# A change to a kernel

A Trainium2 kernel in Tile for eight cores. Each change is traced through the code before it is run; then its result is given, and at the end why.

## The inputs

From the reference program:

~~~python
kernel_name = 'mk_flamingo_gated_d1_seqx_r2_c3399b'
~~~

The reference program's inputs, by name, type and shape, before any split over the cores:

~~~text
x: bfloat16 [4, 1024, 1024]
ctx_2048: bfloat16 [4, 1024, 1024]
g_xattn: bfloat16 [1]
g_ffn: bfloat16 [1]
L0_xattn_Wq: bfloat16 [1024, 1024]
L0_xattn_bq: bfloat16 [1024]
L0_xattn_Wk: bfloat16 [1024, 1024]
L0_xattn_bk: bfloat16 [1024]
L0_xattn_Wv: bfloat16 [1024, 1024]
L0_xattn_bv: bfloat16 [1024]
L0_xattn_Wo: bfloat16 [1024, 1024]
L0_xattn_bo: bfloat16 [1024]
L0_ffn_w_gate: bfloat16 [1024, 64]
L0_ffn_w_shared_up: bfloat16 [1024, 512]
L0_ffn_w_shared_down: bfloat16 [256, 1024]
L0_ffn_w_up: bfloat16 [64, 1024, 256]
L0_ffn_w_down: bfloat16 [64, 128, 1024]
~~~

## The kernel

This version passes the check below.

~~~python
from contextlib import ExitStack
import numpy as np
import ml_dtypes
import concourse.tile as tile
from concourse import mybir, bass
from concourse.mybir import DependencyInfo, DependencyClass, DependencyReason
from concourse.libnrt import PhysicalAddress, get_dma_mask_from_physical, logical_to_physical_core_id
from concourse.kernels.custom_comms.operand import DstId, remote_transfer
GROUPS = [list(range(8))]
F16 = mybir.dt.float16
BF = mybir.dt.bfloat16
F32 = mybir.dt.float32
I32 = mybir.dt.int32
U32 = mybir.dt.uint32
ACT = mybir.ActivationFunctionType
ALU = mybir.AluOpType
AX = mybir.AxisListType
CAP = 512.0
NX = 2
XL = 4
NA = (1, 1)
def input_shard_spec():
    s = (None, ("core_b", "hbm"), None)
    w = (("core_a", "core_b", "hbm"), None)
    e = (("core_b", "hbm"), None, None)
    return {"x": s, "ctx_2048": s, "L0_xattn_Wq": w, "L0_xattn_Wv": w, "L0_xattn_Wo": w,
            "L0_ffn_w_up": e, "L0_ffn_w_down": e}
def sends(tc, cc, sem, items):
    for arm in tc.SwitchCoreId([mybir.EngineType.Pool], n=128):
        r = arm.logical % 8
        base = arm.logical - r
        ps = arm.pa.phys
        for dst_rank, src, dst in items(r):
            pd = logical_to_physical_core_id(base + dst_rank, arm.node_id_4, trn_type="TRN2")
            pa = PhysicalAddress.from_phys(pd)
            m = get_dma_mask_from_physical(ps, pd)
            cc.remote_dma_fused([remote_transfer(dst_ids=[DstId(rid=pa.rid, pnc=pa.pnc)], dma_engine_mask=m,
                                                 remote_sem=sem.sem, src=src, dst=dst)])
def kernel(tc, ins, outs):
    nc = tc.nc
    nc.allow_low_precision(reason="fp16 activations").__enter__()
    nc.allow_non_contiguous_dma(reason="small").__enter__()
    V, S, G, P = nc.vector, nc.scalar, nc.gpsimd, nc.tensor
    out = outs[0]
    pid = nc.partition_id()
    SQ = nc.sync
    f16 = np.float16
    eye = np.eye(128, dtype=np.float32)
    c16 = np.zeros((128, 128 + 128 + 128 + 16 + 8 * 128 + 8 + 128), f16)
    c16[:, 0:128] = eye
    c16[:, 128:256] = np.triu(np.ones((128, 128)), 1)
    c16[:, 256:384] = 1.0
    c16[:, 384:400] = np.arange(16)[None]
    pp_, lo_ = np.arange(128)[:, None], np.arange(128)[None]
    for a in range(8):
        c16[:, 400 + a * 128:400 + (a + 1) * 128] = ((lo_ // 16 == a) & (lo_ % 16 == pp_ // 8))
    c16[:, 1424:1432] = (np.arange(8)[None] == pp_ % 8)
    for rq in range(4):
        for b in range(2):
            c16[:, 1432 + (rq * 2 + b) * 16:1432 + (rq * 2 + b) * 16 + 16] = (rq * 256 + pp_ * 2 + b + 1)
    t_io = nc.inline_tensor(np.broadcast_to(np.repeat(np.arange(16), 128)[None], (128, 2048)).astype(f16), name="t_io")
    t_c16 = nc.inline_tensor(c16, name="t_c16")
    t_idbf = nc.inline_tensor(eye.astype(ml_dtypes.bfloat16), name="t_idbf")
    cf = (1025 + np.arange(128, dtype=np.float32))[:, None].copy()
    t_cf = nc.inline_tensor(cf, name="t_cf")
    qm = np.zeros((8, 64, 8, 16), f16)
    km = np.zeros((9, 64, 8, 16), f16)
    for j in range(8):
        qm[j, :, j, :] = 60000.0
        km[j] = -60000.0
        km[j, :, j, :] = 0.0
    km[8] = 64.0
    t_qm = nc.inline_tensor(qm.reshape(8, 64, 128), name="t_qm")
    t_km = nc.inline_tensor(km.reshape(9, 64, 128), name="t_km")
    fl = np.zeros((8, 2), np.float32)
    fl[4:, 0] = 1.0
    fl[:4, 1] = 1.0
    t_fl = nc.inline_tensor(fl, name="t_fl")
    vd = nc.dram_tensor("vd", [512, 1024], F16)
    rec = [nc.dram_tensor(f"rec{h}", [8, 256, 1024], BF) for h in range(2)]
    xD = [nc.dram_tensor(f"xD{h}", [1024, 1024], F16) for h in range(2)]
    partD = nc.dram_tensor("partD", [3, 128, 2048], F16)
    acc = [[nc.dram_tensor(f"acc{h}{a}", [1024 + 128, 1024], F16) for a in range(NA[h])] for h in range(2)]
    st = ExitStack()
    with st:
        cst = st.enter_context(tc.sbuf_pool(name="cst", bufs=1))
        ps = st.enter_context(tc.psum_pool(name="ps", bufs=1))
        stg = cst.tile([128, 8192], F16, name="stg")
        big = cst.tile([128, 4 * 8192], BF, name="big")
        mine = [cst.tile([128, 8, 32], F32, name=f"mine{h}") for h in range(2)]
        RTs = [cst.tile([128, 8, 2, 16], F32, name=f"RTs{h}") for h in range(2)]
        idbf = cst.tile([128, 128], BF, name="idbf")
        SQ.dma_start(out=idbf[:], in_=t_idbf[:])
        last = {}
        k16 = cst.tile([128, 1560], F16, name="k16")
        id16, tri, ones, iota = k16[:, 0:128], k16[:, 128:256], k16[:, 256:384], k16[:, 384:400]
        selA = k16[:, 400:1424].rearrange("p (a l) -> p a l", a=8)
        diag = k16[:, 1424:1432]
        tkr = k16[:, 1432:1560]
        kf = cst.tile([128, 1], F32, name="kf")
        def mm():
            return ps.tile([128, 512], F32, name="pm", tag="mm", bufs=2)
        ev = [0]
        def evac(o, i):
            ev[0] += 1
            if ev[0] % 2:
                V.tensor_copy(o, i)
            else:
                S.copy(o, i)
        rt = st.enter_context(tc.sbuf_pool(name="rt", bufs=1))
        x2 = [cst.tile([128, 2, 1024], F32, name=f"x2{h}") for h in range(2)]
        xn2T = [cst.tile([128, 8, 256], F16, name=f"xn2T{h}") for h in range(2)]
        st.enter_context(tc.manual_schedule(engines={mybir.EngineType.SP}))
        with tc.collective(replica_groups=GROUPS, shared_outs=[big[:]] + [m[:] for m in mine] + [partD[:]] +
                           [t[:] for t in xD] + [t[:] for t in rec], sems=16) as cc:
            sm_w, sm_rt, sm_x, sm_p, sm_o = cc.sems[0:4], cc.sems[4:6], cc.sems[6:8], cc.sems[8:10], cc.sems[10:12]
            pa = ExitStack()
            qkv = pa.enter_context(tc.sbuf_pool(name="qkv", bufs=1, reuse_waits="tile"))
            pj = pa.enter_context(tc.sbuf_pool(name="pj", bufs=1, reuse_waits="tile"))
            V2 = qkv.tile([128, 64, 128], F16, name="V2")
            Qa = qkv.tile([128, 64, 128], F16, name="Qa")
            Ka = qkv.tile([128, 64, 128], F16, name="Ka")
            V2f, Qaf, Kaf = [t[:].rearrange("p r m -> p (r m)").bitcast(BF) for t in (V2, Qa, Ka)]
            wns = [Qaf[:, i * 1024:(i + 1) * 1024] for i in range(4)]
            wkn = [V2f[:, i * 1024:(i + 1) * 1024] for i in range(8)]
            wown = [Qaf[:, (4 + i) * 1024:(5 + i) * 1024] for i in range(4)]
            xn2 = [pj.tile([128, 2, 1024], F16, name=f"xn2{h}") for h in range(2)]
            ct = [stg[:, 0:2048].bitcast(BF).rearrange("p (b c) -> p b c", b=2), xn2[0][:].bitcast(BF)]
            xt = [stg[:, 2048:4096].bitcast(BF).rearrange("p (b c) -> p b c", b=2), xn2[1][:].bitcast(BF)]
            cT = [stg[:, 4096 + h * 2048:6144 + h * 2048].bitcast(BF).rearrange("p (c t) -> p c t", c=8) for h in range(2)]
            xg2 = cst.tile([128, 1024], F16, name="xg2")
            xgb = [stg[:, 0:1024], stg[:, 1024:2048], xg2[:]]
            yb = [stg[:, (2 + i) * 1024:(3 + i) * 1024] for i in range(2)]
            xgTb = [stg[:, (4 + i) * 1024:(5 + i) * 1024].rearrange("p (c t) -> p c t", c=8) for i in range(2)]
            bvo = pj.tile([128, 2, 1024], BF, name="bvo")
            bvb, bob = bvo[:, 0], bvo[:, 1]
            nat = pj.tile([128, 2, 1024], F16, name="nat")
            natn = [0]
            def natb():
                natn[0] += 1
                return nat[:, natn[0] % 2]
            wsu = [nat[:].rearrange("p b c -> p (b c)").bitcast(BF).rearrange("p (c e) -> p c e", c=4),
                   bvo[:].rearrange("p b c -> p (b c)").rearrange("p (c e) -> p c e", c=4)]
            wsdf = stg[:, 6144:8192].bitcast(BF)
            wsd = wsdf.rearrange("p (c e) -> p c e", c=2)
            wx = [(wsu[0].rearrange("p c e -> p (c e)"), bvb), (wsdf, bob)]
            qn = pid // 4
            def load_in(t, name, h):
                SQ.dma_start(out=t, in_=ins[name][bass.ds(qn + 2 * h, 1)].rearrange("n (p b) c -> p (n b) c", b=2))
            names = ("L0_xattn_Wk", "L0_xattn_Wv", "L0_xattn_Wq", "L0_xattn_Wo")
            bqk = cst.tile([16, 128], BF, name="bqk")
            SQ.dma_start(out=bqk[0:8], in_=ins["L0_xattn_bq"][:].rearrange("(o p) -> o p", p=128))
            SQ.dma_start(out=bqk[8:16], in_=ins["L0_xattn_bk"][:].rearrange("(o p) -> o p", p=128))
            SQ.dma_start(out=wkn[0], in_=ins[names[0]][0:128])
            load_in(ct[0], "ctx_2048", 0)
            SQ.dma_start(out=wns[1], in_=ins[names[1]][:])
            for i in range(1, 8):
                SQ.dma_start(out=wkn[i], in_=ins[names[0]][i * 128:i * 128 + 128])
                if i == 3:
                    SQ.dma_start(out=wns[2], in_=ins[names[2]][:])
            load_in(ct[1], "ctx_2048", 1)
            load_in(xt[0], "x", 0)
            SQ.dma_start(out=k16[:], in_=t_c16[:])
            SQ.dma_start(out=wns[3], in_=ins[names[3]][:])
            def wtr(dst, src, eng=None):
                tt = ps.tile([128, 8, 128], BF, name="tt", tag="tr", bufs=2)
                for c in range(8):
                    P.transpose(tt[:, c], src[:, c * 128:c * 128 + 128], idbf[:])
                (evac if eng is None else V.tensor_copy)(dst, tt[:].rearrange("p c o -> p (c o)"))
            def wshare(i):
                wtr(wown[i], wns[i], V)
                dst = big[:, i * 8192:(i + 1) * 8192].rearrange("p (r f) -> p r f", r=8)
                cc.remote_dma_broadcast_einops(dst, wown[i], remote_sem=sm_w[i], repeat="R p f -> S p R f")
                cc.wait_inc(sm_w[i], 16, acquire=[dst])
            wv = [big[:, i * 8192:(i + 1) * 8192].rearrange("p (o c m) -> p o c m", o=8, c=8) for i in range(4)]
            gtmp = cst.tile([128, 2], BF, name="gtmp")
            SQ.dma_start(out=gtmp[:, 0:1], in_=ins["g_xattn"][:].unsqueeze(0).to_broadcast([128, 1]))
            SQ.dma_start(out=gtmp[:, 1:2], in_=ins["g_ffn"][:].unsqueeze(0).to_broadcast([128, 1]))
            SQ.dma_start(out=bvb, in_=ins["L0_xattn_bv"][:].unsqueeze(0).to_broadcast([128, 1024]))
            SQ.dma_start(out=Ka[64:73], in_=t_km[:])
            SQ.dma_start(out=bob, in_=ins["L0_xattn_bo"][:].unsqueeze(0).to_broadcast([128, 1024]))
            tg = cst.tile([128, 2], F32, name="tg")
            S.preload_act_table_set("natural_log_exp_and_others")
            V.tensor_scalar(tg[:], gtmp[:], 40.0, None, op0=ALU.min)
            S.activation(tg[:], tg[:], ACT.Exp, scale=2.0)
            V.tensor_scalar(tg[:], tg[:], 1.0, None, op0=ALU.add)
            V.reciprocal(tg[:], tg[:])
            V.tensor_scalar(tg[:], tg[:], -2.0, 1.0, op0=ALU.mult, op1=ALU.add)
            bqkf = cst.tile([128, 2, 8], F32, name="bqkf")
            def bias_t():
                bp = ps.tile([128, 16], BF, name="bp", tag="tr", bufs=2)
                P.transpose(bp[:], bqk[:], idbf[0:16, 0:16])
                V.tensor_copy(bqkf[:].rearrange("p a o -> p (a o)"), bp[:])
            def behind(inst, prev):
                i = inst.ins
                p = prev.ins
                tc.add_manual_dep(i, p.name, DependencyInfo(DependencyClass.NoSync, DependencyReason.DATA))
            def layernorm(xin, xout, pool, after=None):
                stt = pool.tile([128, 2, 6], F32, name="stt", tag="stt", bufs=2)
                mv = pool.tile([128, 2], F32, name="mv", tag="mv", bufs=2)
                for h in range(2):
                    bi = V.bn_stats(stt[:, h], xin[:, h * 512:h * 512 + 512])
                    if after is not None:
                        behind(bi, after)
                V.bn_aggr(mv[:], stt[:])
                rs = pool.tile([128, 1], F32, name="rs", tag="rs", bufs=2)
                V.tensor_scalar(rs[:], mv[:, 1:2], 1e-5, None, op0=ALU.add)
                S.activation(rs[:], rs[:], ACT.Ln)
                S.activation(rs[:], rs[:], ACT.Exp, scale=-0.5)
                V.tensor_scalar(xout, xin, mv[:, 0:1], rs[:], op0=ALU.subtract, op1=ALU.mult)
            xT = [None, None]
            def prep_c(h):
                for b in range(2):
                    t2 = ps.tile([128, 8, 128], BF, name="t2", tag="tr", bufs=2)
                    for c in range(8):
                        P.transpose(t2[:, c], ct[h][:, b, c * 128:c * 128 + 128], idbf[:])
                    evac(cT[h][:, :, b * 128:b * 128 + 128], t2[:])
            def prep_x(h):
                xT[h] = pj.tile([128, 8, 256], F16, name="xTh", tag="xaT", bufs=2)
                for b in range(2):
                    xn = natb()
                    layernorm(xt[h][:, b], xn, pj, last["qk"])
                    yield
                    t1 = ps.tile([128, 8, 128], F16, name="t1", tag="tr", bufs=2)
                    for c in range(8):
                        P.transpose(t1[:, c], xn[:, c * 128:c * 128 + 128], id16)
                    evac(xT[h][:, :, b * 128:b * 128 + 128], t1[:])
                for b in range(2):
                    V.scalar_tensor_tensor(x2[h][:, b], bob, tg[:, 0:1], xt[h][:, b], op0=ALU.mult, op1=ALU.add)
            def proj_qk(dst, W, src, bi, lo, n, pre=None):
                for oc in range(8):
                    if pre:
                        pre(oc)
                    pm = mm()
                    for c in range(8):
                        P.matmul(pm[:, 0:n], W[:, oc, c], src[:, c], start=c == 0, stop=c == 7)
                    for od in range(2):
                        o = dst[0:64].rearrange("p r (t h) -> p (r t) h", h=16)[:, lo:lo + n, 2 * oc + od]
                        i = pm[od * 64:od * 64 + 64, 0:n]
                        bb = bqkf[od * 64:od * 64 + 64, bi, oc:oc + 1]
                        if od:
                            S.activation(o, i, ACT.Identity, bias=bb)
                        else:
                            last["qk"] = V.tensor_scalar(o, i, bb, None, op0=ALU.add)
                    yield
            def proj(h):
                yield from proj_k(h)
                yield from proj_v(h)
                yield from proj_q(h)
            def proj_k(h, pre=None):
                yield from proj_qk(Ka, wv[0], cT[h], 1, h * 256, 256, pre)
            def proj_v(h):
                for b2 in range(2):
                    b = 2 * h + b2
                    vs = natb()
                    for hf in range(2):
                        pm = mm()
                        for c in range(8):
                            P.matmul(pm[:], cT[h][:, c, b2 * 128:b2 * 128 + 128], wv[1][:, hf * 4:hf * 4 + 4, c, :], start=c == 0, stop=c == 7)
                        V.tensor_tensor(vs[:, hf * 512:hf * 512 + 512], pm[:], bvb[:, hf * 512:hf * 512 + 512], op=ALU.add)
                        yield
                    SQ.dma_start(out=vd[b * 128:b * 128 + 128, :], in_=vs)
                    SQ.dma_start(out=V2[:, b * 16:b * 16 + 16, 0:64],
                                 in_=vd[b * 128:b * 128 + 128, :].rearrange("n (g d) -> (n g) d", d=64).rearrange("(r p) d -> p r d", p=128))
            def proj_q(h):
                yield from proj_qk(Qa, wv[2], xT[h][:], 0, h * 256, 256)
            def zero():
                zt = pj.tile([128, 256], F16, name="zt", tag="zt", bufs=1)
                V.tensor_scalar(zt[:], k16[:, 0:256], 1e9, None, op0=ALU.is_gt)
                for h in range(2):
                    for i in range(9):
                        for a in acc[h]:
                            SQ.dma_start(out=a[i * 128:i * 128 + 128, :].rearrange("p (a c) -> p a c", a=4), in_=zt[:].unsqueeze(1).to_broadcast([128, 4, 256]))
                            yield
            aTs = []
            def attn_max(h):
                for b in range(2):
                    g0 = h * 32 + b * 16
                    nmax = pj.tile([128, 16], F32, name="nmax", tag="nmax", bufs=2)
                    for q in range(4):
                        pm = ps.tile([128, 4, 128], F32, name="psc", tag="sc", bufs=2)
                        for j in range(4):
                            g = g0 + q * 4 + j
                            P.matmul(pm[:, j], Qa[0:72, g], Ka[0:72, g], start=True, stop=True)
                        V.tensor_reduce(nmax[:, q * 4:q * 4 + 4], pm[:], axis=AX.X, op=ALU.max, negate=True)
                        yield
                    nm16 = pj.tile([128, 16], F16, name="nm16", tag="nm16", bufs=2)
                    V.tensor_scalar(nm16[:], nmax[:], 1.0 / 64, None, op0=ALU.mult)
                    tm = ps.tile([16, 128], F16, name="tm", tag="tr", bufs=2)
                    P.transpose(tm[:], nm16[:], id16)
                    nmT = pj.tile([16, 128], F16, name="nmT", tag="nmT", bufs=2)
                    V.tensor_copy(nmT[:], tm[:])
                    SQ.dma_start(out=Qa[72:73, g0:g0 + 16, :], in_=nmT[:])
            def attn(h):
                aT = pj.tile([128, 8, 256], F16, name="aT", tag="xaT", bufs=2)
                aTs.append(aT)
                def scores(q):
                    pm = ps.tile([128, 4, 128], F32, name="psc", tag="sc", bufs=2)
                    for j in range(4):
                        g = h * 32 + q * 4 + j
                        P.matmul(pm[:, j], Ka[0:73, g], Qa[0:73, g], start=True, stop=True)
                    pt = pj.tile([128, 4, 128], F16, name="pt", tag="pt", bufs=2)
                    S.activation(pt[:], pm[:], ACT.Exp)
                    return pt
                def values(q, pt):
                    pv = ps.tile([128, 4, 128], F32, name="pv", tag="pv", bufs=2)
                    for j in range(4):
                        g = h * 32 + q * 4 + j
                        P.matmul(pv[:, j], V2[:, g], pt[:, j], start=True, stop=True)
                    rl = pj.tile([64, 512], F32, name="rl", tag="rl", bufs=2)
                    S.activation(rl[:], pv[64:128].rearrange("p j m -> p (j m)"), ACT.Ln)
                    S.activation(rl[:], rl[:], ACT.Exp, scale=-1.0)
                    for od in range(2):
                        a = pv[0:64].rearrange("p j (t h) -> p (j t) h", h=16)[:, :, od::2].rearrange("p n h -> p h n")
                        r_ = rl[:].rearrange("p (n h) -> p n h", h=16)[:, :, od::2].rearrange("p n h -> p h n")
                        V.tensor_tensor(aT[od * 64:od * 64 + 64, :, q * 32:q * 32 + 32], a, r_, op=ALU.mult)
                pt = scores(0)
                for q in range(8):
                    nx = scores(q + 1) if q < 7 else None
                    yield
                    values(q, pt)
                    pt = nx
                    yield
            def wo_ln2(h):
                aT = aTs[h]
                for b in range(2):
                    for hf in range(2):
                        pm = mm()
                        for c in range(8):
                            P.matmul(pm[:], aT[:, c, b * 128:b * 128 + 128], wv[3][:, hf * 4:hf * 4 + 4, c, :], start=c == 0, stop=c == 7)
                        sl = x2[h][:, b, hf * 512:hf * 512 + 512]
                        V.scalar_tensor_tensor(sl, pm[:], tg[:, 0:1], sl, op0=ALU.mult, op1=ALU.add)
                        yield
                    layernorm(x2[h][:, b], xn2[h][:, b], cst)
                    t1 = ps.tile([128, 8, 128], F16, name="t1", tag="tr", bufs=2)
                    for c in range(8):
                        P.transpose(t1[:, c], xn2[h][:, b, c * 128:c * 128 + 128], id16)
                    evac(xn2T[h][:, :, b * 128:b * 128 + 128], t1[:])
                    yield
            def gate(h):
                for b in range(2):
                    pg = ps.tile([128, 64], F32, name="pg", tag="sc", bufs=2)
                    for c in range(8):
                        P.matmul(pg[:], xn2T[h][:, c, b * 128:b * 128 + 128], wg[:, c], start=c == 0, stop=c == 7)
                    s = cst.tile([128, 64], F32, name="s", tag="s", bufs=2)
                    V.tensor_scalar(s[:], pg[:], -80.0, None, op0=ALU.max)
                    S.activation(s[:], s[:], ACT.Exp, scale=-1.0)
                    V.tensor_scalar(s[:], s[:], 1.0, None, op0=ALU.add)
                    V.reciprocal(s[:], s[:])
                    m8 = cst.tile([128, 8], F32, name="m8", tag="m8", bufs=2)
                    V.max(m8[:], s[:])
                    sm = cst.tile([128, 1], F32, name="sm", tag="sm", bufs=2)
                    V.tensor_reduce(sm[:], m8[:, 0:6], axis=AX.X, op=ALU.add)
                    V.reciprocal(sm[:], sm[:])
                    V.memset(m8[:, 6:8], -1.0)
                    rp = cst.tile([128, 64], F32, name="rp", tag="rp", bufs=2)
                    V.match_replace(rp[:], m8[:], s[:], -2.0)
                    V.tensor_scalar(rp[:], rp[:], 0.0, None, op0=ALU.is_lt)
                    V.tensor_scalar(s[:], s[:], sm[:], 1e-30, op0=ALU.mult, op1=ALU.max)
                    for s2 in range(2):
                        V.tensor_tensor(RTs[h][:, s2 * 4:s2 * 4 + 4, b, :], s[:].rearrange("p (q e) -> p q e", q=4),
                                        rp[:].rearrange("p (q e) -> p q e", q=4), op=ALU.mult)
            qr = pid % 4
            base = [cst.tile([128, 16], F32, name=f"base{h}") for h in range(2)]
            def exchange(h):
                cc.remote_dma_broadcast_einops(mine[h][:], RTs[h][:].rearrange("p s b e -> p s (b e)"), remote_sem=sm_rt[h],
                                               rearrange="R p S f -> S p R f")
                cc.wait_inc(sm_rt[h], 16, acquire=[mine[h][:]])
                SQ.dma_start(out=xD[h][bass.ds(qr * 256, 256), :].rearrange("(p b) c -> p (b c)", b=2), in_=xn2[h][:].rearrange("p b c -> p (b c)"))
                def items(r):
                    dst = xD[h][(r % 4) * 256:(r % 4) * 256 + 256, :].rearrange("(p b) c -> p (b c)", b=2)
                    return [(r ^ k, xn2[h][:].rearrange("p b c -> p (b c)"), dst) for k in (1, 2, 3)]
                sends(tc, cc, sm_x[h], items)
                cc.wait_inc(sm_x[h], 48, acquire=[xD[h][:]])
            def swiglu(o, g, v, n):
                e1 = rt.tile([128, 256], F32, name="e1", tag="e1", bufs=2)
                e = e1[:, 0:n]
                V.tensor_scalar(e, g, -80.0, None, op0=ALU.max)
                S.activation(e, e, ACT.Exp, scale=-1.0)
                S.activation(e, e, ACT.Ln, bias=1.0)
                S.activation(e, e, ACT.Exp, scale=-1.0)
                V.tensor_tensor(e, e, g, op=ALU.mult)
                V.tensor_tensor(o, e, v, op=ALU.mult)
            def shared(h):
                hT = cst.tile([128, 2, 256], F16, name="hT", tag="hT", bufs=1)
                for k in range(2):
                    pm = mm()
                    for y in range(2):
                        for c in range(8):
                            P.matmul(pm[:, y * 256:y * 256 + 256], wsu[c // 4][:, c % 4, (y * 2 + k) * 128:(y * 2 + k) * 128 + 128], xn2T[h][:, c, :], start=c == 0, stop=c == 7)
                    swiglu(hT[:, k], pm[:, 256:512], pm[:, 0:256], 256)
                    yield
                for b in range(2):
                    for hf in range(2):
                        pm = mm()
                        for k in range(2):
                            P.matmul(pm[:], hT[:, k, b * 128:b * 128 + 128], wsd[:, k, hf * 512:hf * 512 + 512], start=k == 0, stop=k == 1)
                        sl = x2[h][:, b, hf * 512:hf * 512 + 512]
                        V.scalar_tensor_tensor(sl, pm[:], tg[:, 1:2], sl, op0=ALU.mult, op1=ALU.add)
                        yield
            RR = [None, None]
            def route(h):
                T = {}
                m3 = mine[h][:]
                mq = rt.tile([128, 4, 2, 16], F32, name="mq", tag="mq", bufs=1)
                mqf = mq[:].rearrange("p r b e -> p r (b e)")
                V.tensor_scalar(mqf, m3[:, 0:4], flg[:, 1:2], None, op0=ALU.mult)
                V.scalar_tensor_tensor(mqf, m3[:, 4:8], flg[:, 0:1], mqf, op0=ALU.mult, op1=ALU.add)
                mk = rt.tile([128, 4, 2, 16], F16, name="mk", tag="mk", bufs=1)
                V.tensor_scalar(mk[:], mq[:], 0.0, None, op0=ALU.is_gt)
                ma = rt.tile([128, 8, 2, 16], F16, name="ma", tag="ma", bufs=1)
                V.tensor_scalar(ma[:].rearrange("p r b e -> p r (b e)"), m3, 0.0, None, op0=ALU.is_gt)
                yield
                pc = ps.tile([128, 16, 16], F32, name="pc", tag="sc", bufs=2)
                P.matmul(pc[:].rearrange("p k e -> p (k e)"), ones, ma[:].rearrange("p r b e -> p (r b e)"), start=True, stop=True)
                cl = rt.tile([128, 2, 16], F32, name="cl", tag="cl", bufs=1)
                for q in range(2):
                    V.tensor_reduce(cl[:, q], pc[:, q * 8:q * 8 + 8].rearrange("p k e -> p e k"), axis=AX.X, op=ALU.add)
                if h == 0:
                    V.tensor_tensor(base[1][:], cl[:, 0], cl[:, 1], op=ALU.add)
                bs = rt.tile([128, 16], F32, name="bs", tag="bs", bufs=1)
                V.scalar_tensor_tensor(bs[:], cl[:, 0], flg[:, 0:1], base[h][:], op0=ALU.mult, op1=ALU.add)
                nq = rt.tile([128, 16], F32, name="nq", tag="nq", bufs=1)
                V.tensor_scalar(nq[:], cl[:, 0], flg[:, 1:2], None, op0=ALU.mult)
                V.scalar_tensor_tensor(nq[:], cl[:, 1], flg[:, 0:1], nq[:], op0=ALU.mult, op1=ALU.add)
                ms = rt.tile([128, 4, 16], F16, name="ms", tag="ms", bufs=1)
                V.tensor_tensor(ms[:], mk[:, :, 0], mk[:, :, 1], op=ALU.add)
                pp = ps.tile([128, 4, 16], F32, name="pp", tag="sc", bufs=2)
                P.matmul(pp[:], tri, ms[:], start=True, stop=False)
                for j in range(1, 4):
                    P.matmul(pp[:, j:4], ones, ms[:, 0:4 - j], start=False, stop=j == 3)
                pos = rt.tile([128, 4, 2, 16], F32, name="pos", tag="pos", bufs=1)
                V.tensor_copy(pos[:, :, 0], pp[:])
                V.tensor_tensor(pos[:, :, 1], pp[:], mk[:, :, 0], op=ALU.add)
                ok = rt.tile([128, 8, 16], F32, name="ok", tag="ok", bufs=1)
                w16 = rt.tile([128, 8, 16], F16, name="w16", tag="w16", bufs=1)
                posv = pos[:].rearrange("p r b e -> p (r b) e")
                V.tensor_tensor(ok[:], posv, bs[:].unsqueeze(1).to_broadcast([128, 8, 16]), op=ALU.add)
                V.scalar_tensor_tensor(w16[:].rearrange("p k e -> p (k e)"), ok[:].rearrange("p k e -> p (k e)"), CAP,
                                       mq[:].rearrange("p r b e -> p (r b e)"), op0=ALU.is_lt, op1=ALU.mult)
                p1 = rt.tile([128, 128], F32, name="p1", tag="p1", bufs=1)
                V.scalar_tensor_tensor(p1[:], pos[:].rearrange("p r b e -> p (r b e)"), 1.0, mk[:].rearrange("p r b e -> p (r b e)"),
                                       op0=ALU.add, op1=ALU.mult)
                pi = rt.tile([128, 128], I32, name="pi", tag="pi", bufs=1)
                V.tensor_scalar(pi[:], p1[:], -1.0, None, op0=ALU.add)
                ai = rt.tile([128, 128], I32, name="ai", tag="ai", bufs=1)
                bi = rt.tile([128, 128], I32, name="bi", tag="bi", bufs=1)
                V.tensor_scalar(ai[:], pi[:], 4, None, op0=ALU.arith_shift_right)
                V.tensor_scalar(bi[:], pi[:], 15, None, op0=ALU.bitwise_and)
                af = rt.tile([128, 128], F16, name="af", tag="af", bufs=1)
                bf_ = rt.tile([128, 128], F16, name="bf_", tag="bf_", bufs=1)
                V.tensor_copy(af[:], ai[:])
                V.tensor_copy(bf_[:], bi[:])
                afb = af[:].unsqueeze(1).to_broadcast([128, 16, 128])
                bfb = bf_[:].unsqueeze(1).to_broadcast([128, 16, 128])
                V.tensor_tensor(Bw, bf_[:].rearrange("p (m e) -> p m e", e=8).unsqueeze(1).to_broadcast([128, 16, 16, 8]),
                                iorep.rearrange("p a (m e) -> p a m e", e=8), op=ALU.is_equal)
                V.tensor_tensor(AV[:, 1], afb, iorep, op=ALU.is_equal)
                V.tensor_tensor(AV[:, 0], AV[:, 1], tkr.unsqueeze(1).to_broadcast([128, 16, 128]), op=ALU.mult)
                V.tensor_tensor(AV[:, 1], AV[:, 1], w16[:].rearrange("p k e -> p (k e)").unsqueeze(1).to_broadcast([128, 16, 128]), op=ALU.mult)
                yield
                LL = ps.tile([128, 2, 2, 2, 8], F32, name="LL", tag="sc", bufs=2)
                Lms = []
                for eg in range(2):
                    L = ps.tile([128, 2, 16, 8], F32, name="L", tag="pv", bufs=2)
                    for k in range(8):
                        o_ = k * 16 + eg * 8
                        P.matmul(L[:], Bh[:, (k * 2 + eg) * 128:(k * 2 + eg) * 128 + 128], AV[:, :, :, o_:o_ + 8], start=k == 0, stop=k == 7)
                    Lm = rt.tile([128, 2, 16, 8], F16, name="Lm", tag="Lm", bufs=2)
                    V.tensor_tensor(Lm[:].rearrange("p v a e -> p (v a) e"), L[:].rearrange("p v a e -> p (v a) e"),
                                    diag.unsqueeze(1).to_broadcast([128, 32, 8]), op=ALU.mult)
                    Lms.append(Lm)
                yield
                for eg in range(2):
                    for a in range(8):
                        P.matmul(LL[:, eg].rearrange("p v h e -> p (v h) e"), selA[:, a], Lms[eg][:, :, a::8, :].rearrange("p v h e -> p (v h) e"), start=a == 0, stop=a == 7)
                yield
                NT = 16 + NX
                f = rt.tile([128, 2, NT], F32, name="f", tag="f", bufs=2)
                for eg in range(2):
                    V.tensor_copy(f[:, :, eg * 8:eg * 8 + 8], LL[:, eg, :, 0, :])
                fo = rt.tile([128, 2, 16], F32, name="fo", tag="fo", bufs=1)
                for eg in range(2):
                    V.tensor_copy(fo[:, :, eg * 8:eg * 8 + 8], LL[:, eg, :, 1, :])
                xe = rt.tile([128, 16], F32, name="xe", tag="xe", bufs=1)
                V.tensor_scalar(xe[:], nq[:], 128.0, None, op0=ALU.is_gt)
                cs = rt.tile([128, 2, 16], F32, name="cs", tag="cs", bufs=1)
                V.tensor_copy(cs[:, 0], xe[:])
                cur = 0
                for d in (1, 2, 4, 8):
                    V.tensor_copy(cs[:, 1 - cur, 0:d], cs[:, cur, 0:d])
                    V.tensor_tensor(cs[:, 1 - cur, d:16], cs[:, cur, d:16], cs[:, cur, 0:16 - d], op=ALU.add)
                    cur = 1 - cur
                exn = rt.tile([128, NX], F32, name="exn", tag="exn", bufs=1)
                for xi in range(NX):
                    mx = rt.tile([128, 16], F32, name="mx", tag="mx", bufs=2)
                    V.scalar_tensor_tensor(mx[:], cs[:, cur], float(xi + 1), xe[:], op0=ALU.is_equal, op1=ALU.mult)
                    t_ = rt.tile([128, 3, 16], F32, name="t_", tag="t_", bufs=2)
                    V.tensor_tensor(t_[:, 0:2], fo[:], mx[:].unsqueeze(1).to_broadcast([128, 2, 16]), op=ALU.mult)
                    V.tensor_tensor(t_[:, 2], mx[:], iota, op=ALU.mult)
                    r3 = rt.tile([128, 3], F32, name="r3", tag="r3", bufs=2)
                    V.tensor_reduce(r3[:], t_[:], axis=AX.X, op=ALU.add)
                    V.tensor_copy(f[:, :, 16 + xi], r3[:, 0:2])
                    V.tensor_copy(exn[:, xi:xi + 1], r3[:, 2:3])
                exi = rt.tile([128, NX], I32, name="exi", tag="exi", bufs=2)
                V.tensor_copy(exi[:], exn[:])
                gi = rt.tile([128, NT], U32, name="gi", tag="gi", bufs=2)
                V.tensor_scalar(gi[:], f[:, 0], -1.0, 0.0, op0=ALU.add, op1=ALU.max)
                si = rt.tile([128, NT], U32, name="si", tag="si", bufs=2)
                z_ = rt.tile([128, NT], F32, name="z_", tag="z_", bufs=1)
                V.tensor_scalar(z_[:], f[:, 0], 0.0, kf[:, 0:1], op0=ALU.is_equal, op1=ALU.mult)
                V.scalar_tensor_tensor(si[:], f[:, 0], -1.0, z_[:], op0=ALU.add, op1=ALU.add)
                RR[h] = (gi, si, f, exi)
            def moe(seq):
                N = len(seq)
                D = 3
                def gather(i):
                    h, t = seq[i]
                    G.indirect_dma_start(out=xgb[i % D], out_offset=None, in_=xD[h][:], in_offset=bass.IndirectOffsetOnAxis(ap=RR[h][0][:, t:t + 1], axis=0))
                def extra(h, xi):
                    ev_ = SQ.value_load(RR[h][3][0:1, xi:xi + 1], min_val=0, max_val=15)
                    SQ.dma_start(out=wx[xi][0].rearrange("p (c m) -> p c m", c=8), in_=ins["L0_ffn_w_up"][bass.ds(ev_, 1)].rearrange("n (c p) m -> p (n c) m", p=128))
                    SQ.dma_start(out=wx[xi][1], in_=ins["L0_ffn_w_down"][bass.ds(ev_, 1)].rearrange("n p m -> p (n m)"))
                def W(t):
                    if t < 16:
                        return WU[t], WD[t]
                    return wx[t - 16][0].rearrange("p (c m) -> p c m", c=8), wx[t - 16][1]
                def turn(i):
                    tp = ps.tile([128, 8, 128], F16, name="tp", tag="tr", bufs=2)
                    for c in range(8):
                        P.transpose(tp[:, c], xgb[i % D][:, c * 128:c * 128 + 128], id16)
                    V.tensor_copy(xgTb[i % 2], tp[:])
                def up(i):
                    wu = W(seq[i][1])[0]
                    pu = mm()
                    for y in range(2):
                        for c in range(8):
                            P.matmul(pu[:, y * 128:y * 128 + 128], wu[:, c, y * 128:y * 128 + 128], xgTb[i % 2][:, c], start=c == 0, stop=c == 7)
                    hh = rt.tile([128, 128], F16, name="hh", tag="hh", bufs=2)
                    swiglu(hh[:], pu[:, 0:128], pu[:, 128:256], 128)
                    return hh
                def down(i, hh):
                    h, t = seq[i]
                    wd = W(t)[1]
                    gi, si, f, exi = RR[h]
                    y = yb[i % 2]
                    for hf in range(2):
                        pd = ps.tile([128, 512], F32, name="pd", tag="pv", bufs=2)
                        P.matmul(pd[:], hh[:], wd[:, hf * 512:hf * 512 + 512], start=True, stop=True)
                        S.activation(y[:, hf * 512:hf * 512 + 512], pd[:], ACT.Copy, scale=f[:, 1, t:t + 1])
                    G.indirect_dma_start(out=acc[h][0][:], out_offset=bass.IndirectOffsetOnAxis(ap=si[:, t:t + 1], axis=0),
                                         in_=y, in_offset=None, compute_op=ALU.add)
                xload = {0: False, 1: False}
                for i in range(D):
                    gather(i)
                turn(0)
                prev = None
                for i in range(N):
                    if i + 1 < N:
                        turn(i + 1)
                    if i + D < N:
                        gather(i + D)
                    hh = up(i)
                    if prev is not None:
                        down(i - 1, prev)
                    prev = hh
                    for h in range(2):
                        if i == (4, 15)[h]:
                            for xi in range(NX):
                                extra(h, xi)
                    yield i
                down(N - 1, prev)
                yield N
            def pdst(h, k):
                return partD[k] if h == 0 else big[:, k * 2048:k * 2048 + 2048].bitcast(F16)
            def ret_send(h):
                rows = lambda lo: acc[h][0][lo, :].rearrange("(p b) c -> p (b c)", b=2)
                def items(r):
                    return [(r ^ k, rows(slice((r ^ k) % 4 * 256, (r ^ k) % 4 * 256 + 256)), pdst(h, k - 1)) for k in (1, 2, 3)]
                sends(tc, cc, sm_p[h], items)
            fl = lambda t: t.rearrange("p c t -> p (c t)")
            def ret_add(h):
                own, bufs = fl(aTs[0][:]), [fl(xn2[0][:]), fl(aTs[1][:])]
                SQ.dma_start(out=own, in_=acc[h][0][bass.ds(qr * 256, 256), :].rearrange("(p b) c -> p (b c)", b=2))
                cc.wait_inc(sm_p[h], 16 * 3, acquire=[partD[:] if h == 0 else big[:, 0:6144]])
                ob = fl(xn2[1][:]).bitcast(BF)
                x2f = x2[h][:].rearrange("p b c -> p (b c)")
                if h == 0:
                    for i in range(3):
                        t = bufs[i % 2]
                        SQ.dma_start(out=t, in_=partD[i])
                        V.tensor_tensor(own, own, t, op=ALU.add)
                        yield
                    V.scalar_tensor_tensor(ob, own, tg[:, 1:2], x2f, op0=ALU.mult, op1=ALU.add)
                else:
                    for q in range(2):
                        c = slice(q * 1024, q * 1024 + 1024)
                        for i in range(3):
                            V.tensor_tensor(own[:, c], own[:, c], pdst(1, i)[:, c], op=ALU.add)
                        V.scalar_tensor_tensor(ob[:, c], own[:, c], tg[:, 1:2], x2f[:, c], op0=ALU.mult, op1=ALU.add)
                yield
            def ret_out(h):
                ob = fl(xn2[1][:]).bitcast(BF)
                sends(tc, cc, sm_o[h], lambda r: [(0, ob, rec[h][r].rearrange("(p b) c -> p (b c)", b=2))])
            def final(h, lo, hi):
                with tc.If(pid == 0):
                    if lo == 0:
                        cc.wait_inc(sm_o[h], 16 * 4 + 8 * 4, acquire=[rec[h][:]])
                    of = out[:].rearrange("n t c -> (n t) c")
                    for r in range(lo, hi):
                        SQ.dma_start(out=of[h * 2048 + r * 256:h * 2048 + r * 256 + 256], in_=rec[h][r])
            SQ.dma_start(out=kf[:], in_=t_cf[:])
            flg = cst.tile([128, 2], F32, name="flg")
            wg = cst.tile([128, 8, 64], BF, name="wg")
            V.memset(base[0][:], 0.0)
            scrA = big[:, 0:8192].bitcast(F16)
            AV = scrA[:, 0:4096].rearrange("p (v a m) -> p v a m", v=2, a=16)
            Bh = scrA[:, 4096:6144]
            Bw = Bh.rearrange("p (m b e) -> p b m e", b=16, e=8)
            iorep = scrA[:, 6144:8192].rearrange("p (a m) -> p a m", a=16)
            def run(*gs):
                for g in gs:
                    for _ in g:
                        pass
            def take(g, n):
                for _ in range(n):
                    next(g, None)
            WU, WD = [None] * 16, [None] * 16
            for k in range(2):
                for i in range(4):
                    e, o = i + 9 * k, k * 4096
                    WU[e] = (V2f if i < 2 else Qaf)[:, o + (i % 2) * 2048:o + (i % 2) * 2048 + 2048]
                    WD[e] = Kaf[:, o + i * 1024:o + i * 1024 + 1024]
            for i in range(5):
                WU[4 + i] = big[:, 8192 + i * 3072:8192 + i * 3072 + 2048]
                WD[4 + i] = big[:, 8192 + i * 3072 + 2048:8192 + i * 3072 + 3072]
            for i in range(3):
                WU[13 + i] = big[:, 24576 + i * 3072:24576 + i * 3072 + 2048]
                WD[13 + i] = big[:, 24576 + i * 3072 + 2048:24576 + i * 3072 + 3072] if i < 2 else big[:, 23552:24576]
            WU = [w.rearrange("p (c m) -> p c m", c=8) for w in WU]
            def loadw(lo, hi):
                for e in range(lo, hi):
                    SQ.dma_start(out=WU[e], in_=ins["L0_ffn_w_up"][e].rearrange("(c p) m -> p c m", p=128))
                    SQ.dma_start(out=WD[e], in_=ins["L0_ffn_w_down"][e])
            def run(*gs):
                for g in gs:
                    for _ in g:
                        pass
            def take(g, n):
                for _ in range(n):
                    next(g, None)
            gd = cst.tile([1, 2], F32, name="gd")
            def guard(h):
                SQ.dma_start(out=gd[:, 0:1], in_=mine[h][0:1, 0, 0:1])
            def pace(i):
                SQ.dma_start(out=gd[:, 1:2], in_=yb[i % 2][0:1, 0:2].bitcast(F32))
            prep_c(0)
            wtr(big[:, 0:1024], wkn[0])
            wshare(1)
            bias_t()
            wsh = {2: 2, 4: 3}
            def pre(oc):
                if oc:
                    wtr(big[:, oc * 1024:oc * 1024 + 1024], wkn[oc])
                if oc in wsh:
                    wshare(wsh[oc])
            run(proj_k(0, pre))
            for i in range(2):
                SQ.dma_start(out=Qa[64:72, i * 32:i * 32 + 32], in_=t_qm[:, i * 32:i * 32 + 32])
            load_in(xt[1], "x", 1)
            SQ.dma_start(out=flg[:], in_=t_fl[bass.ds(pid, 1), :].to_broadcast([128, 2]))
            SQ.dma_start(out=wg[:], in_=ins["L0_ffn_w_gate"][:].rearrange("(c p) e -> p c e", p=128))
            for i in range(4):
                G.memset(V2[:, i * 16:i * 16 + 16, 64:128], 1.0)
            prep_c(1)
            run(prep_x(0))
            for i, _ in enumerate(proj_k(1)):
                pass
            SQ.dma_start(out=scrA[:, 6144:8192], in_=t_io[:])
            run(proj_v(0))
            z = zero()
            for _ in proj_q(0):
                take(z, 1)
            v1, q1, px = proj_v(1), proj_q(1), prep_x(1)
            for i, _ in enumerate(attn_max(0)):
                if i % 2:
                    take(v1, 1)
                take(z, 1)
            run(v1)
            run(px)
            take(q1, 2)
            for i, _ in enumerate(attn(0)):
                if i % 2:
                    take(q1, 1)
            run(z)
            run(q1)
            loadw(4, 9)
            loadw(0, 4)
            am = attn_max(1)
            for _ in wo_ln2(0):
                take(am, 1)
            run(am)
            gate(0)
            exchange(0)
            guard(0)
            for c in range(2):
                SQ.dma_start(out=wsu[c], in_=ins["L0_ffn_w_shared_up"][c * 512:c * 512 + 512].rearrange("(c p) e -> p c e", p=128))
            SQ.dma_start(out=wsd, in_=ins["L0_ffn_w_shared_down"][:].rearrange("(c p) e -> p c e", p=128))
            a1 = attn(1)
            take(a1, 8)
            r0 = route(0)
            take(r0, 1)
            take(a1, 2)
            take(r0, 1)
            run(a1)
            loadw(9, 13)
            wo1 = wo_ln2(1)
            take(wo1, 2)
            take(r0, 2)
            run(r0)
            run(wo1)
            gate(1)
            exchange(1)
            guard(1)
            loadw(13, 16)
            LEAD = 14
            tA = list(range(8)) + [16, 17] + list(range(8, 16))
            tB = list(range(12)) + [16, 17] + list(range(12, 16))
            seq = [(0, t) for t in tA[:LEAD]]
            for k in range(len(tA)):
                seq.append((1, tB[k]))
                if LEAD + k < len(tA):
                    seq.append((0, tA[LEAD + k]))
            lastA = max(i for i, x in enumerate(seq) if x[0] == 0)
            m = moe(seq)
            run(shared(0))
            take(m, 2)
            run(shared(1))
            take(m, LEAD - 6)
            run(route(1))
            a0 = None
            for i in m:
                k = i - lastA
                if k == 2:
                    ret_send(0)
                    a0 = ret_add(0)
                if k >= 4 and i < len(seq) - 1:
                    if k <= 12:
                        pace(i - 1)
                    if k < 8:
                        take(a0, 1)
                    if k == 8:
                        ret_out(0)
                    if 9 <= k <= 12:
                        final(0, 2 * (k - 9), 2 * (k - 9) + 2)
            ret_send(1)
            run(ret_add(1))
            ret_out(1)
            final(1, 0, 8)
            pa.close()
~~~

## The check

Each version is built for the chip and then run in the instruction-level simulator with its race detector on. The run must end, and the outputs must be finite and agree with the reference within bounds. A version can fail by a data race, a semaphore race, a deadlock, NaN or inf, wrong values, a read of memory that it has not written, or a refusal by the build. The simulator fills memory that was never written with NaN and refuses most reads of bytes that still belong to an earlier tile. Tile gives a tile its slot at its first write; tiles of one tag take their slots in the order in which the code first writes them, while other ready work may be reordered; a deadlock over slots is found when the kernel is built.

## Change 1, to the kernel above

~~~diff
--- before.py
+++ after.py
@@ -399,6 +399,48 @@
                         V.scalar_tensor_tensor(sl, pm[:], tg[:, 1:2], sl, op0=ALU.mult, op1=ALU.add)
                         yield
             RR = [None, None]
+            wfb = [cst.tile([128, 128], F16, name=f"wfb{h}") for h in range(2)]
+            ovf = cst.tile([128, 2], F32, name="ovf")
+            ovi = cst.tile([128, 1], I32, name="ovi")
+            def dense_rest():
+                V.tensor_tensor(ovf[:, 0:1], ovf[:, 0:1], ovf[:, 1:2], op=ALU.add)
+                V.tensor_copy(ovi[:], ovf[:, 0:1])
+                flag = nc.values_load(ovi[0:1, 0:1], min_val=0, max_val=32)
+                wu = big[:, 0:2048].rearrange("p (c m) -> p c m", c=8)
+                wd = big[:, 2048:3072]
+                xa = big[:, 3072:5120].bitcast(F16)
+                xT_ = big[:, 5120:6144].bitcast(F16).rearrange("p (c t) -> p c t", c=8)
+                ya = big[:, 6144:8192].bitcast(F16)
+                with tc.If(flag > 0):
+                    with tc.For_i(0, 64, 1) as it:
+                        e, q = it // 4, it % 4
+                        SQ.dma_start(out=wu, in_=ins["L0_ffn_w_up"][bass.ds(e, 1)].rearrange("n (c p) m -> p (n c) m", p=128))
+                        SQ.dma_start(out=wd, in_=ins["L0_ffn_w_down"][bass.ds(e, 1)].rearrange("n p m -> p (n m)"))
+                        for h in range(2):
+                            rows = acc[h][0][bass.ds(q * 256, 256), :].rearrange("(p b) c -> p (b c)", b=2)
+                            SQ.dma_start(out=xa, in_=xD[h][bass.ds(q * 256, 256), :].rearrange("(p b) c -> p (b c)", b=2))
+                            SQ.dma_start(out=ya, in_=rows)
+                            wc = rt.tile([128, 2], F16, name="wc", tag="wc", bufs=1)
+                            wcf = rt.tile([128, 2], F32, name="wcf", tag="wcf", bufs=1)
+                            SQ.dma_start(out=wc[:], in_=wfb[h][:].rearrange("p (q b e) -> p q b e", b=2, e=16)[:, bass.ds(q, 1), :, bass.ds(e, 1)].rearrange("p q b e -> p (q b e)"))
+                            V.tensor_copy(wcf[:], wc[:])
+                            for b in range(2):
+                                tp = ps.tile([128, 8, 128], F16, name="tp", tag="tr", bufs=2)
+                                for c in range(8):
+                                    P.transpose(tp[:, c], xa[:, b * 1024 + c * 128:b * 1024 + c * 128 + 128], id16)
+                                V.tensor_copy(xT_, tp[:])
+                                pu = mm()
+                                for y in range(2):
+                                    for c in range(8):
+                                        P.matmul(pu[:, y * 128:y * 128 + 128], wu[:, c, y * 128:y * 128 + 128], xT_[:, c], start=c == 0, stop=c == 7)
+                                hh = rt.tile([128, 128], F16, name="hf", tag="hf", bufs=1)
+                                swiglu(hh[:], pu[:, 0:128], pu[:, 128:256], 128)
+                                for hf in range(2):
+                                    pd = ps.tile([128, 512], F32, name="pd", tag="pv", bufs=2)
+                                    P.matmul(pd[:], hh[:], wd[:, hf * 512:hf * 512 + 512], start=True, stop=True)
+                                    sl = ya[:, b * 1024 + hf * 512:b * 1024 + hf * 512 + 512]
+                                    V.scalar_tensor_tensor(sl, pd[:], wcf[:, b:b + 1], sl, op0=ALU.mult, op1=ALU.add)
+                            SQ.dma_start(out=rows, in_=ya)
             def route(h):
                 T = {}
                 m3 = mine[h][:]
@@ -444,7 +486,7 @@
                 pi = rt.tile([128, 128], I32, name="pi", tag="pi", bufs=1)
                 V.tensor_scalar(pi[:], p1[:], -1.0, None, op0=ALU.add)
                 ai = rt.tile([128, 128], I32, name="ai", tag="ai", bufs=1)
-                bi = rt.tile([128, 128], I32, name="bi", tag="bi", bufs=1)
+                bi = pi
                 V.tensor_scalar(ai[:], pi[:], 4, None, op0=ALU.arith_shift_right)
                 V.tensor_scalar(bi[:], pi[:], 15, None, op0=ALU.bitwise_and)
                 af = rt.tile([128, 128], F16, name="af", tag="af", bufs=1)
@@ -493,15 +535,22 @@
                     cur = 1 - cur
                 exn = rt.tile([128, NX], F32, name="exn", tag="exn", bufs=1)
                 for xi in range(NX):
-                    mx = rt.tile([128, 16], F32, name="mx", tag="mx", bufs=2)
+                    mx = rt.tile([128, 16], F32, name="mx", tag="mx", bufs=1)
                     V.scalar_tensor_tensor(mx[:], cs[:, cur], float(xi + 1), xe[:], op0=ALU.is_equal, op1=ALU.mult)
-                    t_ = rt.tile([128, 3, 16], F32, name="t_", tag="t_", bufs=2)
+                    t_ = rt.tile([128, 3, 16], F32, name="t_", tag="t_", bufs=1)
                     V.tensor_tensor(t_[:, 0:2], fo[:], mx[:].unsqueeze(1).to_broadcast([128, 2, 16]), op=ALU.mult)
                     V.tensor_tensor(t_[:, 2], mx[:], iota, op=ALU.mult)
                     r3 = rt.tile([128, 3], F32, name="r3", tag="r3", bufs=2)
                     V.tensor_reduce(r3[:], t_[:], axis=AX.X, op=ALU.add)
                     V.tensor_copy(f[:, :, 16 + xi], r3[:, 0:2])
                     V.tensor_copy(exn[:, xi:xi + 1], r3[:, 2:3])
+                thr = rt.tile([128, 16], F32, name="thr", tag="thr", bufs=1)
+                V.tensor_scalar(thr[:], cs[:, cur], float(NX), None, op0=ALU.is_le)
+                V.tensor_scalar(thr[:], thr[:], 128.0, 128.0, op0=ALU.mult, op1=ALU.add)
+                V.tensor_tensor(ok[:], posv, thr[:].unsqueeze(1).to_broadcast([128, 8, 16]), op=ALU.is_ge)
+                V.tensor_tensor(wfb[h][:].rearrange("p (k e) -> p k e", e=16), ok[:], w16[:], op=ALU.mult)
+                V.tensor_tensor(xe[:], nq[:], thr[:], op=ALU.is_gt)
+                V.tensor_reduce(ovf[:, h:h + 1], xe[:], axis=AX.X, op=ALU.add)
                 exi = rt.tile([128, NX], I32, name="exi", tag="exi", bufs=2)
                 V.tensor_copy(exi[:], exn[:])
                 gi = rt.tile([128, NT], U32, name="gi", tag="gi", bufs=2)
@@ -741,6 +790,8 @@
             a0 = None
             for i in m:
                 k = i - lastA
+                if k == 1:
+                    dense_rest()
                 if k == 2:
                     ret_send(0)
                     a0 = ret_add(0)
~~~

### Trace

1. The hunks in order.
 - New `wfb` (two [128,128] F16 tiles), `ovf` and `ovi` in pool `cst`, and a function `dense_rest()`. It touches `big[:, 0:8192]`, `acc`, `xD`, new rt tags `wc`, `wcf` and `hf`, PSUM tags `tr`, `mm` and `pv`, and uses `tc.If` around `tc.For_i`.
 - `bi = pi` replaces a tile.
 - `mx` and `t_` go from 2 bufs to 1. A new `thr` is added, `ok` and `xe` are rewritten, and `wfb[h]` and `ovf[:, h:h+1]` are written.
 - `dense_rest()` is called at `k == 1`.

2. Space. Sizes are bytes per partition, with small tiles padded to 32.
 - `cst` before: stg 16384, big 65536, mine 2048, RTs 2048, idbf 256, k16 3136, kf 32, x2 16384, xn2T 8192, xg2 2048, bqk 256, gtmp and tg 64, bqkf 64, hT 1024, gate tiles 1152, base 128, layernorm 256, flg 32, wg 1024, gd 32. The total is 120096.
 - `qkv` is 49152.
 - `pj`: xn2 8192, bvo 4096, nat 4096, xaT 8192, layernorm 256, zt 512, nmax 128, nm16 64, nmT 512, pt 2048, rl 4096. The total is 32192.
 - `rt` before: e1 2048, mq 512, mk 256, ma 512, cl 128, bs and nq 128, ms 128, pos 512, ok 512, w16 256, p1, pi, ai and bi 2048, af and bf_ 512, Lm 1024, f 320, fo 128, xe 64, cs 128, exn 32, mx 128, t_ 384, r3 64, exi 64, gi and si 384, z_ 96, hh 512. The total is 10880.
 - The sum before is 212320. The Trainium skill's SBUF page gives about 208 KiB usable.
 - Added: wfb 512, ovf and ovi 64, thr 64, wc and wcf 64, hf 256, together 960. Removed: bi 512, mx 64, t_ 192, together 768.
 - The net is +192, giving 212512. It fits with about 300 to spare.

3. Does `bi = pi` destroy a value still needed? `ai` is computed from `pi` first, then `V.tensor_scalar(bi[:], pi[:], 15, ...)` overwrites `pi` in place with identical patterns. `af` reads `ai` and `bf_` reads `bi`. No later line reads the old `pi`. Closed.

4. Single-buffered `mx` and `t_`. For xi=0, `t_` is last read by the `r3` reduction. For xi=1, `mx` is written after all readers of the first `mx` in program order, so the single slot can be released. No cycle forms, because nothing of xi=0 waits on xi=1.

5. Threshold arithmetic. `cs[:, cur]` is the inclusive count of experts with more than 128 tokens. `thr` is 256 where the count is at most 2, otherwise 128. An expert with `xe`=0 and count 3 gets 128, but its `nq` is at most 128, so no `pos` that carries weight reaches it. The third overfull expert gets 128 and its positions from 128 up enter `wfb`. The first two get 256, matching tiles t and 16+xi. Weights come from `w16`, which already holds the mask and the CAP test. `ok` was last read by `w16`'s producer, so its rewrite harms nothing. `xe` is rewritten after both `mx` uses and `t_`. `exn`, `f` and `exi` are unaffected.

6. Who writes `ovf` before it is read? `route(0)` writes column 0 and `route(1)` writes column 1, both run to the end before `for i in m`. `nq` comes from a ones-matmul, so partition 0 holds the same count as all others, between 0 and 16. The sum fits `max_val=32`. `ovi` is a 4-byte tile filled by `V.tensor_copy` before `nc.values_load`.

7. Position of the call. `seq` has 14 A entries, then B0, A14, B1, A15, B2, A16, B3, A17. So `lastA` = 14+7 = 21. At i=22 the generator has done `up(22)` and `down(21)`, so the last h=0 scatter has been written into the program. `ret_send(0)` comes at i=23, after the correction. The h=1 scatters for i of 22 and later come after the If. They and the row updates name the same `acc[1]`, which Tile orders.

8. Slots across the If. Live at that point is `hh` of `up(22)`, in tag `hh`. The loop uses tag `hf`, so it does not need that slot. `turn(23)` does not precede the call at i=22 unless issued in the same trip: it does, as `turn(i + 1)`, and its `tp` is already copied to `xgTb`. `pu` of up(22) is consumed by `swiglu`, and `pd` of down(21) by the Copy. Hence tags `tr`, `mm`, `pv` and `e1` have no reader stranded behind the If. Inside, `hf` with bufs=1 goes write, two matmuls, release, next b. No deadlock is found.

9. Overwritten memory. `big[:, 0:8192]` holds AV, Bh and iorep, last read in `route(1)`. Expert weights start at 8192: `WU[4]` is at 8192 and `WD[15]` at 23552. Offsets 0:2048, 2048:3072, 3072:5120, 5120:6144 and 6144:8192 do not overlap. `xa` is 2048 columns, matching [128, 2*1024] rows, and `xT_` is 8x128. Closed.

10. Could a peer's `ret_send(1)` write `big[:, 0:6144]` while the loop uses it? On the peer's Pool queue it follows `ret_out(0)`, which reads `ob`. `ob` depends on `partD` through `cc.wait_inc(sm_p[h], 48...)`, which needs this core's `ret_send(0)`. That reads `acc[0]` and follows the If; the loop's back edge is a draining barrier. So the remote write is ordered after. Closed even when the branch is taken.

11. Operand legality. `scalar_tensor_tensor` takes one PSUM tensor (`pd`) and an F32 [128,1] scalar. The F16 transpose goes to an F16 PSUM tile. bf16 weights against F16 tokens also occur in `up`. `wd[:, 512]` gives a 2 KiB output, one bank. The `wc` load is a dynamically offset two-element slice of `wfb`: q is one, b two with step 16, e one, giving [128,2]. All loop DMAs are on SP, plain and without cast. Whether the builder accepts `values_load` and `For_i` inside this manual SP schedule is decided by unprinted lines.

12. Values if the branch runs: `ya` gains the gated product times weight only where `wfb` is nonzero, and is stored back before the next trip reads it, with the loop barrier between trips. Scattered entries for those positions are not counted twice, because only tiles below `thr` are gathered. If the flag is 0 the output is as before.

13. Weighing. No fault was found. The riskiest access is the reuse of `big[:, 0:6144]` against peers' returns, closed by the `partD` wait ahead of `ret_out(0)`. What remains is builder acceptance of the nested control flow and the thin margin of about 300 bytes. The forecast is that it passes.

Verdict before the run: it passes the check (chance of passing: 69 in 100).

### Result

The version passed the check.

## Why change 1 passed

A near version deadlocked:

~~~text
concourse.bass_interp.DeadlockException: Deadlock detected!
Tile hh_3986 (needed by I-3938, BassTileConditionalBlock from kernel.py::414) is waiting for a slot of tag 'hh' (without tag= or offset=, a tile's tag is its name) of pool 'rt' (bufs=2); only 1 of that tag's slots is held (by hh_3905), but this control-flow block can't start until as many are free as its body uses.
If the tiles on a line above must be live at the same time, raise bufs= for their tag or give some of them another tag.
Core 0, ins I-4132, InstMatmult from kernel.py::580 deadlocked waiting for instruction I-4090, InstMatmult from kernel.py::430 to start in instruction I-4132
[cut]
~~~

From that version to this one:

~~~diff
--- before.py
+++ after.py
@@ -434,5 +434,5 @@
                                     for c in range(8):
                                         P.matmul(pu[:, y * 128:y * 128 + 128], wu[:, c, y * 128:y * 128 + 128], xT_[:, c], start=c == 0, stop=c == 7)
-                                hh = rt.tile([128, 128], F16, name="hh", tag="hh", bufs=2)
+                                hh = rt.tile([128, 128], F16, name="hf", tag="hf", bufs=1)
                                 swiglu(hh[:], pu[:, 0:128], pu[:, 128:256], 128)
                                 for hf in range(2):
@@ -536,7 +536,7 @@
                 exn = rt.tile([128, NX], F32, name="exn", tag="exn", bufs=1)
                 for xi in range(NX):
-                    mx = rt.tile([128, 16], F32, name="mx", tag="mx", bufs=2)
+                    mx = rt.tile([128, 16], F32, name="mx", tag="mx", bufs=1)
                     V.scalar_tensor_tensor(mx[:], cs[:, cur], float(xi + 1), xe[:], op0=ALU.is_equal, op1=ALU.mult)
-                    t_ = rt.tile([128, 3, 16], F32, name="t_", tag="t_", bufs=2)
+                    t_ = rt.tile([128, 3, 16], F32, name="t_", tag="t_", bufs=1)
                     V.tensor_tensor(t_[:, 0:2], fo[:], mx[:].unsqueeze(1).to_broadcast([128, 2, 16]), op=ALU.mult)
                     V.tensor_tensor(t_[:, 2], mx[:], iota, op=ALU.mult)
~~~

The place most likely to break is the slot of the hidden tile that is still alive across `dense_rest()`. At `k == 1` the loop variable is 22, since `lastA` is 21. The generator has run `hh = up(i)` and `down(i - 1, prev)` for 22, so the `hh` of trip 22 is still waiting for `down(22)`, which the code writes after the block.

The near version's body took its own hidden tile from the same place: `name="hh", tag="hh", bufs=2`. Its message gives the deciding rule: the control-flow block "can't start until as many are free as its body uses". It names tag 'hh' with two slots, one held by hh_3905, which must be the tile of `up(22)`: it is the only `hh` written before the block and read after it. The body writes four tiles of this tag, two for `h` times two for `b`, so it uses both slots and needs both free. The held slot is freed only after the two matmuls of `down(22)`; these first write `pd` tiles of tag `pv`, whose slots go in the order in which the code first writes them, and the block's body first writes its own `pd` tiles of that tag earlier in the code, so neither can go first. The message also shows I-4132 waiting for I-4090 to start.

The version here asks for `name="hf", tag="hf", bufs=1`. Nothing outside the loop uses that tag, so its slot is free when the block starts, and inside the body each tile is finished with before the next is written. The PSUM tags shared with the loop, `tr`, `mm` and `pv`, have their earlier readers written before the call. The other changed lines, `mx` and `t_`, do not touch tag `hh`; they free 256 bytes, which is the size of `hf`.

On a chip. No chip run of this version is shown, and a pass in the simulator leaves that open.

The trace in hindsight. The forecast was right. Step 8 decided it: it finds the `hh` of `up(22)` live and notes "The loop uses tag `hf`, so it does not need that slot". It does not state the block rule that the message prints. 

Recounted, the space sum in step 2 holds: 212320 + 960 - 768 = 212512 bytes, about 300 below about 212,800. In step 7, `lastA` is 21.

Step 11 rested on unprinted builder lines for `values_load` and `For_i` under the manual SP schedule; the pass settles that the builder accepts them here. Whether the test's inputs ever make the flag positive is not shown, so the branch of step 12 is not shown to have run. The arithmetic of step 5 runs in `route` either way, but only the flag and the branch use its results, so the values in `wfb` are not shown to have been tested.

To carry over. When a conditional block or a loop is put into the middle of a software pipeline, list the tiles that are written before it and read after it, and check that its body takes no slots from their tags that it needs free to start.
